# Last batch's attention output projection, mean square and hidden normalisation moved into the first trip of the expert pipeline, on all four compute engines

A Trainium2 kernel in raw Bass, reviewed for correctness before it was run.

## The reference

~~~python
import numpy as np
import jax
import jax.numpy as jnp
def _softmax(x, axis=-1):
    return jax.nn.softmax(x, axis=axis)
def _gelu(x):
    return jax.nn.gelu(x, approximate=True)
def _silu(x):
    return jax.nn.silu(x)
def _sigmoid(x):
    return jax.nn.sigmoid(x)
def _layernorm(x, axis=-1, eps=1e-05):
    m = jnp.mean(x, axis=axis, keepdims=True)
    v = jnp.var(x, axis=axis, keepdims=True)
    return (x - m) / jnp.sqrt(v + eps)
def _scatter_add(tgt, idx, src, axis=0):
    return tgt.at[idx].add(src)
def _segment_sum(src, seg, n):
    return jax.ops.segment_sum(src, seg, n)
kernel_name = 'mk_flamingo_gated_d1_seqx_r8_097795'
def setup_inputs(seed: int=0):
    np.random.seed(seed)
    _w = jnp.asarray
    def _rec_inputs():
        import jax
        import jax.numpy as jnp
        _rk = jax.random.key(seed)
        x = 7.22e-05 + 1 * jax.random.normal(jax.random.fold_in(_rk, 1), (4, 512, 128), jnp.float32)
        _lenS = 512 - jax.random.randint(jax.random.fold_in(_rk, 7), (4,), 0, max(1, 512 // 4) + 1, jnp.int32)
        _lenS2 = 32 - jax.random.randint(jax.random.fold_in(_rk, 8), (4,), 0, max(1, 32 // 4) + 1, jnp.int32)
        _ctx_1024P = jax.random.normal(jax.random.fold_in(_rk, 11), (4, 16, 128), jnp.float32)
        _ctx_1024c = jax.random.dirichlet(jax.random.fold_in(_rk, 511), 0.3 * jnp.ones((16,), jnp.float32), (4, 32))
        _ctx_1024t = jnp.einsum('bsk,bkd->bsd', _ctx_1024c, _ctx_1024P)
        _ctx_1024t = _ctx_1024t * jax.lax.rsqrt(jnp.mean(jnp.square(_ctx_1024t)) + 1e-12) * 0.953939
        ctx_1024 = 2.81802e-05 + 1.00001 * (_ctx_1024t + 0.3 * jax.random.normal(jax.random.fold_in(_rk, 611), (4, 32, 128), jnp.float32))
        _g = jax.random.normal(jax.random.fold_in(_rk, 9001), (2, 1), jnp.float32)
        _g = jnp.sign(_g) * jnp.maximum(jnp.abs(_g), 1.0) + (_g == 0) * 1.0
        g_xattn = _g[0]
        g_ffn = _g[1]
        return (x, ctx_1024, g_xattn, g_ffn)
    x, ctx_1024, g_xattn, g_ffn = _rec_inputs()
    def _L0_xattn_setup():
        import jax, jax.numpy as jnp
        import numpy as np
        B, NT, NM, C, H, FF = (8, 128, 256, 128, 8, 512)
        def _ln(x, g, b):
            m = x.mean(-1, keepdims=True)
            v = jnp.mean((x - m) ** 2, axis=-1, keepdims=True)
            return (x - m) / jnp.sqrt(v + 1e-05) * g + b
        key = jax.random.key(seed)
        ks = jax.random.split(key, 8)
        w = lambda k, shape, s=0.02: jax.random.normal(k, shape, dtype=jnp.float32) * s
        return {'tgt': jax.random.normal(ks[0], (B, NT, C), dtype=jnp.float32), 'memory': jax.random.normal(ks[1], (B, NM, C), dtype=jnp.float32), 'qkv_w': w(ks[2], (3 * C, C)), 'qkv_b': jnp.zeros((3 * C,), jnp.float32), 'sa_out_w': w(ks[3], (C, C)), 'sa_out_b': jnp.zeros((C,), jnp.float32), 'in_proj_w': w(ks[4], (3 * C, C)), 'in_proj_b': jnp.zeros((3 * C,), jnp.float32), 'mha_out_w': w(ks[5], (C, C)), 'mha_out_b': jnp.zeros((C,), jnp.float32), 'lin1_w': w(ks[6], (FF, C)), 'lin1_b': jnp.zeros((FF,), jnp.float32), 'lin2_w': w(ks[7], (C, FF)), 'lin2_b': jnp.zeros((C,), jnp.float32), 'ln1_g': jnp.ones((C,), jnp.float32), 'ln1_b': jnp.zeros((C,), jnp.float32), 'ln2_g': jnp.ones((C,), jnp.float32), 'ln2_b': jnp.zeros((C,), jnp.float32), 'ln3_g': jnp.ones((C,), jnp.float32), 'ln3_b': jnp.zeros((C,), jnp.float32)}
    _L0_xattn_all = _L0_xattn_setup()
    _L0_xattn_in = {k: v for k, v in _L0_xattn_all.items() if k in ('qkv_w', 'qkv_b', 'sa_out_w', 'sa_out_b', 'in_proj_w', 'in_proj_b', 'mha_out_w', 'mha_out_b', 'lin1_w', 'lin1_b', 'lin2_w', 'lin2_b', 'ln1_g', 'ln1_b', 'ln2_g', 'ln2_b', 'ln3_g', 'ln3_b')}
    del _L0_xattn_all
    def _L0_ffn_setup():
        import jax, jax.numpy as jnp
        import numpy as np
        H, KVH, HD, D = (8, 2, 128, 128)
        E, TOPK, FFN = (8, 2, 448)
        THETA, EPS = (1000000.0, 1e-05)
        NBITS, GS = (4, 128)
        QMAX = float(2 ** NBITS - 1)
        NEG = -1e+30
        def qgroup(w):
            shp = w.shape
            w2 = w.reshape(-1, GS)
            wmax = jnp.max(w2, -1, keepdims=True)
            wmin = jnp.min(w2, -1, keepdims=True)
            scales = jnp.clip(wmax - wmin, 1e-05, None) / QMAX
            base = jnp.clip(jnp.round(-wmin / scales), 0.0, QMAX)
            wq = (jnp.clip(jnp.round(w2 / scales) + base, 0.0, QMAX) - base) * scales
            return wq.reshape(shp)
        def rms(x, g):
            return x * jax.lax.rsqrt(jnp.mean(x * x, -1, keepdims=True) + EPS) * g
        def rot_half(x):
            h = x.shape[-1] // 2
            return jnp.concatenate([-x[..., h:], x[..., :h]], axis=-1)
        key = jax.random.key(seed)
        ks = jax.random.split(key, 12)
        B, S = (2, 128)
        n = lambda k, s: 0.02 * jax.random.normal(k, s, dtype=jnp.float32)
        return {'hidden_states': jax.random.normal(ks[0], (B, S, D), dtype=jnp.float32), 'w_q': n(ks[1], (H * HD, D)), 'w_k': n(ks[2], (KVH * HD, D)), 'w_v': n(ks[3], (KVH * HD, D)), 'w_o': n(ks[4], (D, H * HD)), 'g1': jnp.ones((D,), jnp.float32), 'g2': jnp.ones((D,), jnp.float32), 'w_gate': n(ks[5], (E, D)), 'w1': n(ks[6], (E, FFN, D)), 'w3': n(ks[7], (E, FFN, D)), 'w2': n(ks[8], (E, D, FFN))}
    _L0_ffn_all = _L0_ffn_setup()
    _L0_ffn_in = {k: v for k, v in _L0_ffn_all.items() if k in ('w_q', 'w_k', 'w_v', 'w_o', 'g1', 'g2', 'w_gate', 'w1', 'w3', 'w2')}
    del _L0_ffn_all
    return {'x': x, 'ctx_1024': ctx_1024, 'g_xattn': g_xattn, 'g_ffn': g_ffn, 'L0_xattn_qkv_w': _L0_xattn_in['qkv_w'], 'L0_xattn_qkv_b': _L0_xattn_in['qkv_b'], 'L0_xattn_sa_out_w': _L0_xattn_in['sa_out_w'], 'L0_xattn_sa_out_b': _L0_xattn_in['sa_out_b'], 'L0_xattn_in_proj_w': _L0_xattn_in['in_proj_w'], 'L0_xattn_in_proj_b': _L0_xattn_in['in_proj_b'], 'L0_xattn_mha_out_w': _L0_xattn_in['mha_out_w'], 'L0_xattn_mha_out_b': _L0_xattn_in['mha_out_b'], 'L0_xattn_lin1_w': _L0_xattn_in['lin1_w'], 'L0_xattn_lin1_b': _L0_xattn_in['lin1_b'], 'L0_xattn_lin2_w': _L0_xattn_in['lin2_w'], 'L0_xattn_lin2_b': _L0_xattn_in['lin2_b'], 'L0_xattn_ln1_g': _L0_xattn_in['ln1_g'], 'L0_xattn_ln1_b': _L0_xattn_in['ln1_b'], 'L0_xattn_ln2_g': _L0_xattn_in['ln2_g'], 'L0_xattn_ln2_b': _L0_xattn_in['ln2_b'], 'L0_xattn_ln3_g': _L0_xattn_in['ln3_g'], 'L0_xattn_ln3_b': _L0_xattn_in['ln3_b'], 'L0_ffn_w_q': _L0_ffn_in['w_q'], 'L0_ffn_w_k': _L0_ffn_in['w_k'], 'L0_ffn_w_v': _L0_ffn_in['w_v'], 'L0_ffn_w_o': _L0_ffn_in['w_o'], 'L0_ffn_g1': _L0_ffn_in['g1'], 'L0_ffn_g2': _L0_ffn_in['g2'], 'L0_ffn_w_gate': _L0_ffn_in['w_gate'], 'L0_ffn_w1': _L0_ffn_in['w1'], 'L0_ffn_w3': _L0_ffn_in['w3'], 'L0_ffn_w2': _L0_ffn_in['w2']}
def reference(x, ctx_1024, g_xattn, g_ffn, L0_xattn_qkv_w, L0_xattn_qkv_b, L0_xattn_sa_out_w, L0_xattn_sa_out_b, L0_xattn_in_proj_w, L0_xattn_in_proj_b, L0_xattn_mha_out_w, L0_xattn_mha_out_b, L0_xattn_lin1_w, L0_xattn_lin1_b, L0_xattn_lin2_w, L0_xattn_lin2_b, L0_xattn_ln1_g, L0_xattn_ln1_b, L0_xattn_ln2_g, L0_xattn_ln2_b, L0_xattn_ln3_g, L0_xattn_ln3_b, L0_ffn_w_q, L0_ffn_w_k, L0_ffn_w_v, L0_ffn_w_o, L0_ffn_g1, L0_ffn_g2, L0_ffn_w_gate, L0_ffn_w1, L0_ffn_w3, L0_ffn_w2):
    import jax
    import jax.numpy as jnp
    def _L0_xattn_ref(tgt, memory, qkv_w, qkv_b, sa_out_w, sa_out_b, in_proj_w, in_proj_b, mha_out_w, mha_out_b, lin1_w, lin1_b, lin2_w, lin2_b, ln1_g, ln1_b, ln2_g, ln2_b, ln3_g, ln3_b):
        import jax, jax.numpy as jnp
        import numpy as np
        B, NT, NM, C, H, FF = (8, 128, 256, 128, 8, 512)
        def _ln(x, g, b):
            m = x.mean(-1, keepdims=True)
            v = jnp.mean((x - m) ** 2, axis=-1, keepdims=True)
            return (x - m) / jnp.sqrt(v + 1e-05) * g + b
        Bx, N, Cx = tgt.shape
        qkv = tgt @ qkv_w.T + qkv_b
        q, k, v = jnp.split(qkv, 3, axis=-1)
        scores = jnp.einsum('bnc,bmc->bnm', q, k) * jnp.sqrt(jnp.float32(Cx))
        diag = jnp.eye(N, dtype=bool)
        scores = jnp.where(diag[None, :, :], scores, -jnp.inf)
        attn = jax.nn.softmax(scores, axis=-1)
        sa = jnp.einsum('bnm,bmc->bnc', attn, v) @ sa_out_w.T + sa_out_b
        x = _ln(tgt + sa, ln1_g, ln1_b)
        d = Cx // H
        wq, wk, wv = jnp.split(in_proj_w, 3, axis=0)
        bq, bk, bv = jnp.split(in_proj_b, 3, axis=0)
        qh = (x @ wq.T + bq).reshape(Bx, N, H, d).transpose(0, 2, 1, 3)
        kh = (memory @ wk.T + bk).reshape(Bx, -1, H, d).transpose(0, 2, 1, 3)
        vh = (memory @ wv.T + bv).reshape(Bx, -1, H, d).transpose(0, 2, 1, 3)
        a = jax.nn.softmax(jnp.einsum('bhnd,bhmd->bhnm', qh, kh) / jnp.sqrt(jnp.float32(d)), axis=-1)
        ca = jnp.einsum('bhnm,bhmd->bhnd', a, vh).transpose(0, 2, 1, 3).reshape(Bx, N, Cx)
        ca = ca @ mha_out_w.T + mha_out_b
        x = _ln(x + ca, ln2_g, ln2_b)
        ff = jax.nn.relu(x @ lin1_w.T + lin1_b) @ lin2_w.T + lin2_b
        return _ln(x + ff, ln3_g, ln3_b)
    def _L0_ffn_ref(hidden_states, w_q, w_k, w_v, w_o, g1, g2, w_gate, w1, w3, w2):
        import jax, jax.numpy as jnp
        import numpy as np
        H, KVH, HD, D = (8, 2, 128, 128)
        E, TOPK, FFN = (8, 2, 448)
        THETA, EPS = (1000000.0, 1e-05)
        NBITS, GS = (4, 128)
        QMAX = float(2 ** NBITS - 1)
        NEG = -1e+30
        def qgroup(w):
            shp = w.shape
            w2 = w.reshape(-1, GS)
            wmax = jnp.max(w2, -1, keepdims=True)
            wmin = jnp.min(w2, -1, keepdims=True)
            scales = jnp.clip(wmax - wmin, 1e-05, None) / QMAX
            base = jnp.clip(jnp.round(-wmin / scales), 0.0, QMAX)
            wq = (jnp.clip(jnp.round(w2 / scales) + base, 0.0, QMAX) - base) * scales
            return wq.reshape(shp)
        def rms(x, g):
            return x * jax.lax.rsqrt(jnp.mean(x * x, -1, keepdims=True) + EPS) * g
        def rot_half(x):
            h = x.shape[-1] // 2
            return jnp.concatenate([-x[..., h:], x[..., :h]], axis=-1)
        B, S, _ = hidden_states.shape
        T = B * S
        xn = rms(hidden_states, g1)
        q = (xn @ qgroup(w_q).T).reshape(B, S, H, HD).transpose(0, 2, 1, 3)
        k = (xn @ qgroup(w_k).T).reshape(B, S, KVH, HD).transpose(0, 2, 1, 3)
        v = (xn @ qgroup(w_v).T).reshape(B, S, KVH, HD).transpose(0, 2, 1, 3)
        k = qgroup(k)
        pos = jnp.arange(S, dtype=jnp.float32)
        inv = 1.0 / THETA ** (jnp.arange(0, HD, 2, dtype=jnp.float32) / HD)
        freqs = pos[:, None] * inv[None, :]
        emb = jnp.concatenate([freqs, freqs], axis=-1)
        cos = jnp.cos(emb)[None, None]
        sin = jnp.sin(emb)[None, None]
        q = q * cos + rot_half(q) * sin
        k = k * cos + rot_half(k) * sin
        rep = H // KVH
        k = jnp.repeat(k, rep, axis=1)
        v = jnp.repeat(v, rep, axis=1)
        v = qgroup(v)
        scores = jnp.einsum('bhqd,bhkd->bhqk', q, k) / np.float32(np.sqrt(HD))
        causal = jnp.tril(jnp.ones((S, S), dtype=bool))
        scores = jnp.where(causal[None, None], scores, NEG)
        attn = jax.nn.softmax(scores, axis=-1)
        o = jnp.einsum('bhqk,bhkd->bhqd', attn, v).transpose(0, 2, 1, 3).reshape(B, S, H * HD)
        h = hidden_states + o @ qgroup(w_o).T
        hn = rms(h, g2).reshape(T, D)
        logits = hn @ w_gate.T
        probs = jax.nn.softmax(logits, axis=-1)
        tv, ti = jax.lax.top_k(probs, TOPK)
        tv = tv / jnp.sum(tv, axis=-1, keepdims=True)
        rw = jnp.zeros((T, E), hn.dtype).at[jnp.arange(T)[:, None], ti].set(tv)
        moe = jnp.zeros((T, D), hn.dtype)
        for e in range(E):
            up = jax.nn.silu(hn @ qgroup(w1[e]).T) * (hn @ qgroup(w3[e]).T)
            moe = moe + rw[:, e:e + 1] * (up @ qgroup(w2[e]).T)
        return h + moe.reshape(B, S, D)
    x = x + jnp.tanh(g_xattn[0]) * _L0_xattn_ref(_layernorm(x, axis=-1), ctx_1024, L0_xattn_qkv_w, L0_xattn_qkv_b, L0_xattn_sa_out_w, L0_xattn_sa_out_b, L0_xattn_in_proj_w, L0_xattn_in_proj_b, L0_xattn_mha_out_w, L0_xattn_mha_out_b, L0_xattn_lin1_w, L0_xattn_lin1_b, L0_xattn_lin2_w, L0_xattn_lin2_b, L0_xattn_ln1_g, L0_xattn_ln1_b, L0_xattn_ln2_g, L0_xattn_ln2_b, L0_xattn_ln3_g, L0_xattn_ln3_b)
    x = x + jnp.tanh(g_ffn[0]) * _L0_ffn_ref(_layernorm(x, axis=-1), L0_ffn_w_q, L0_ffn_w_k, L0_ffn_w_v, L0_ffn_w_o, L0_ffn_g1, L0_ffn_g2, L0_ffn_w_gate, L0_ffn_w1, L0_ffn_w3, L0_ffn_w2)
    return x
_drawn_inputs = setup_inputs
def setup_inputs(seed=0):
    import zlib
    import numpy as np
    out = dict(_drawn_inputs(seed))
    spreads = {'L0_xattn_qkv_b': (0.0, 0.8),
     'L0_xattn_sa_out_b': (0.0, 0.1),
     'L0_xattn_in_proj_b': (0.0, 0.8),
     'L0_xattn_mha_out_b': (0.0, 0.1),
     'L0_xattn_lin1_b': (0.0, 0.57),
     'L0_xattn_lin2_b': (0.0, 0.1),
     'L0_xattn_ln1_g': (1.0, 0.2),
     'L0_xattn_ln1_b': (0.0, 0.1),
     'L0_xattn_ln2_g': (1.0, 0.2),
     'L0_xattn_ln2_b': (0.0, 0.1),
     'L0_xattn_ln3_g': (1.0, 0.2),
     'L0_xattn_ln3_b': (0.0, 0.1),
     'L0_ffn_g1': (1.0, 0.6),
     'L0_ffn_g2': (1.0, 0.6)}
    factors = {'ctx_1024': 6.048,
     'L0_xattn_in_proj_w': 4.905,
     'L0_xattn_mha_out_w': 4.219,
     'L0_ffn_w_q': 8.0,
     'L0_ffn_w_k': 8.0,
     'L0_ffn_w_gate': 6.899,
     'L0_ffn_w1': 5.951,
     'L0_ffn_w3': 5.918,
     'L0_ffn_w2': 5.925}
    for name, (base, spread) in spreads.items():
        noise = np.random.default_rng([zlib.crc32(name.encode()), seed]).standard_normal(out[name].shape)
        drawn = base * np.exp(spread * noise) if base else spread * noise
        out[name] = jnp.asarray(drawn.astype(out[name].dtype))
    for name, factor in factors.items():
        out[name] = (out[name] * factor).astype(out[name].dtype)
    return out
~~~

## The kernel before

This version passed the check below.

Parts that the change does not touch are left out, as marked.

~~~python
from contextlib import ExitStack
import numpy as np
import concourse.bass as bass
from concourse import mybir
ALU = mybir.AluOpType
ACT = mybir.ActivationFunctionType
AX_X = mybir.AxisListType.X
F32 = mybir.dt.float32
F32R = mybir.dt.float32r
BF16 = mybir.dt.bfloat16
U32 = mybir.dt.uint32
U16 = mybir.dt.uint16
P = 128
B, S, D = 4, 512, 128
NT = S // P
NM = 32
XH = 8
XM = XH * NM
XHALF = XM // P
FF = 512
FJ = FF // P
H, KVH = 8, 2
REP = H // KVH
E_, FFN = 8, 448
FT = E_ * FFN // P
PAIR = 2 * FFN // P
NPAIR = E_ // 2
EPS = 1e-5
QMAX = 15.0
MAGIC = 12582912.0
NEG = -1e30
G = B * H
LAG = 2
O_SLOTS = H + LAG
NT2 = NT // 2
NQ0 = H + 2 * KVH + H
Q_WQ, Q_WKV, Q_WO = 0, H, H + 2 * KVH
Q_W1, Q_W3, Q_W2 = NQ0, NQ0 + FT, NQ0 + 2 * FT
NQ = NQ0 + 3 * FT
PK = {}
# ... lines 41 to 45 left out
PK_W = _at
CS = {}
# ... lines 48 to 53 left out
CS_W = _at
E_AT = [0, P, 3 * P, 6 * P]
E_W = 10 * P
PT_AT = [0, 4 * P, 7 * P, 9 * P]
PT_N = [4 * P, 3 * P, 2 * P, 2 * P]
PT_W = 11 * P
W2_RANGE_AT = (6, 7, 8, 14, 15, 16, 17)
ROUTE_AT = (H + 7, 2 * H + 7, 3 * H + 7)
RWT_AT = (2 * H + 4, 3 * H + 4, 4 * H)
SCORE_BANKS = ((2, ((1, 0),)), (0, ((3, 0),)), (1, ((2, 0), (0, 3 * P))))
PT_BANKS = ((3, ((0, 0),)), (4, ((1, 0), (3, 3 * P))), (2, ((2, 2 * P),)))
# ... lines 65 to 72 left out
def block_kernel(nc, x_in, cst_in, pack_in, rows_in, raw0_in, raw1_in, raw2_in, raw3_in, rope_in, mask_in,
                 out, rw_dram):
    with ExitStack() as ctx:
        def sem(name):
            return ctx.enter_context(nc.semaphore(name))
        def sb(scope, name, shape, dt=F32):
            return scope.enter_context(nc.sbuf_tensor(name, shape, dt))
        X = sb(ctx, "x_res", [P, B * NT, D])
        CST = sb(ctx, "consts", [P, CS_W])
# ... lines 82 to 96 left out
        Z = sb(ctx, "z_norm", [P, B, NT, D])
# ... lines 98 to 102 left out
        ROPE = sb(ab, "rope", [P, 4, S])
        MASK_BITS = sb(ab, "mask", [P, 2 * P], U16)
        MASK = MASK_BITS[:, :].bitcast(BF16)
        qrot = sb(ab, "q_scale_swapped", [P, H])
        sa = ExitStack()
        PACK = sb(sa, "pack", [P, PK_W])
        ROWS = sb(sa, "rows", [1, D])
# ... lines 110 to 113 left out
        EA = sb(sa, "xprobs_ff", [P, B, FJ * S])
# ... lines 115 to 120 left out
        VO = sb(sa, "v_out", [P, B, XHALF, D])
# ... lines 122 to 136 left out
        KVY = sb(sbk, "kv_y", [P, NT, 2 * KVH, P])
# ... lines 138 to 145 left out
        EB = sb(sbk, "probs", [P, 3, E_W])
# ... lines 147 to 152 left out
        ab.close()
        up_hi = sb(ctx, "up_hi", [P, 4, S], F32R)
        up_lo = sb(ctx, "up_lo", [P, 4, S], F32R)
        accT = sb(ctx, "moeT", [P, S])
        AB_BYTES = 4 * (H * (D + D // 2) + 2 * 2 * KVH * P + 4 * S + P + H)
        KEPT_BYTES = 4 * (O_SLOTS * S + D + 14 * NT * E_ + NT * E_ + S)
        sb(ctx, "kept", [P, (AB_BYTES + KEPT_BYTES) // 4 - 9 * S])
        RWB = sb(ctx, "rw_bcast", [P, E_, S])
        W2T_hi = sb(ctx, "w2T_hi", [P, FT, D], F32R)
        W2T_lo = sb(ctx, "w2T_lo", [P, FT, D], F32R)
        sil = sb(ctx, "silu", [P, 2, S])
        up = sb(ctx, "up", [P, 2, S])
        wexp = sb(ctx, "weighted", [P, S])
        bank = [ctx.enter_context(nc.psum_tensor(f"bank{i}", [P, 512], F32)) for i in range(8)]
# ... lines 167 to 188 left out
        QG = [(0, NQ0), (Q_W1, FT), (Q_W3, FT), (Q_W2, FT)]
# ... lines 190 to 212 left out
        t3_s, xnhi_s, xnlo_s, kv_mm, kvraw_s, kvpar_s, kvy_s, kvclip_s, vy_s, vclip_s, vint_s, krope_s, krope_dve, kt_mm, kT_s = (sem(n) for n in
            ("T3_done", "xnT_hi_ready", "xnT_lo_ready", "kv_done", "kv_copied", "kv_params", "kv_scaled", "keys_clipped",
             "values_scaled", "values_clipped", "values_ready", "k_rope_ready", "k_rope_ready_dve", "kT_done", "kT_ready"))
        q_mm, qcs_s, q_s, qk_s, rowmax_s, exp_s, rinv_s, probs_s, pt_s, pthi_s, ptlo_s, pv_s, o_s = (sem(n) for n in
            ("q_done", "q_cos_sin", "q_ready", "scores_done", "rowmax_ready", "exp_done", "inv_sum_ready",
             "probs_ready", "probsT_done", "probsT_hi_ready", "probsT_lo_ready", "pv_done", "oT_ready"))
# ... lines 219 to 225 left out
        w2t_s, w2hi_s, w2lo_s = sem("w2T_done"), sem("w2T_hi_ready"), sem("w2T_lo_ready")
        gu_s, silu_s, up_s, uphi_s, uplo_s, down_s, comb_e, acc_s, moeT_s, fin_s = (sem(n) for n in
            ("gate_up_done", "silu_ready", "up_ready", "up_hi_ready", "up_lo_ready", "down_done",
             "expert_weighted", "moe_added", "moe_transposed", "final_ready"))
# ... lines 230 to 251 left out
        WU_A, WU_B, WU_C = NQ0 // 4, (NQ0 + FT) // 4, FT // 4
# ... lines 253 to 263 left out
        WT_U = WU_B + WU_C
        WT_SPLIT = Q_WKV // 4
# ... lines 266 to 290 left out
        GU_GRANT = 4
        EXP_GRANT = 2
# ... lines 293 to 305 left out
        def _(sp):
# ... lines 307 to 320 left out
            for b in range(B):
                sp.wait_ge(rwT_s, b + 1)
                sp.dma_start(rw_dram[b], rwT[:, :]).then_inc(rw_stored, 16)
                if b == B - 2:
                    sp.wait_ge(q_mm, 2 * G)
                    sp.wait_ge(rw_stored, 16)
                    sp.dma_start(RWB[:, :, :], rw_dram[0].partition_broadcast(P)).then_inc(rw_loaded, 16)
            with sp.Fori(1, B) as b:
                sp.wait_ge(rw_stored, 16 * b + 16)
                sp.wait_ge(comb_e, b * E_ + EXP_GRANT)
# ... lines 331 to 339 left out
        def _(pe):
# ... lines 341 to 462 left out
            def prep_kT(b, kv):
# ... lines 464 to 467 left out
                transpose_tiles(bank[6], lambda t: KVY[:, t, kv, :]).then_inc(kt_mm, 1)
            def post_H(b, f):
                pe.wait_ge(o_s, (b + 1) * H)
                misc_free(h_s, 2 * b + f + 1)
                for t in range(NT2):
# ... lines 473 to 476 left out
                ins.then_inc(wo_s, 1)
            def post_T4(b, bk=bank[6]):
                pe.wait_ge(hn_s, b + 1)
                if b < B - 1:
# ... lines 481 to 539 left out
            def pv(g):
# ... lines 541 to 546 left out
                if g:
                    pe.wait_ge(o_s, g)
                for kt in range(NT):
                    w = Vint[:, b % 2, kt, h // REP, :]
# ... lines 551 to 575 left out
                prep_kv(0, t)
            q_half(0, 0)
            q_half(0, 1)
            for kv in range(KVH):
                prep_kT(0, kv)
            pe.wait_ge(x2_s, B)
            for g in range(G + LAG):
                b, hs = divmod(g, H)
                if g + 1 < G:
                    q_half(g + 1, 0)
                if g >= LAG:
                    probs_T(g - LAG, 0)
                    probs_T(g - LAG, 1)
                if g < G:
                    scores(g, 0, 1)
                if g >= LAG:
                    probs_T(g - LAG, 2)
                if b + 1 < B:
                    if hs == 0:
                        prep_T3(b + 1)
                    elif hs <= 3:
                        prep_kv(b + 1, (0, 2, 3)[hs - 1])
                if g in RWT_AT:
                    post_rwT(RWT_AT.index(g))
                if g < G:
                    scores(g, 1, 2)
                if g + 1 < G:
                    q_half(g + 1, 1)
                if g < G:
                    scores(g, 2, 3)
                if b + 1 < B and hs == 1:
                    prep_kv(b + 1, 1)
                if 1 <= b < B:
                    if hs in (LAG, LAG + 1):
                        post_H(b - 1, hs - LAG)
                    {4: post_T4, 5: post_logits}.get(hs, lambda b_: None)(b - 1)
                if b + 1 < B and hs == H - 1:
                    prep_kT(b + 1, 0)
                if 1 <= b < B and hs == 0:
                    prep_kT(b, 1)
                for n in w2_uses(g):
                    w2_T(n)
                if g >= LAG:
                    pv(g - LAG)
            post_H(B - 1, 0)
            post_H(B - 1, 1)
            def gate_up(b, j):
                pe.wait_ge(up_s, b * FT + (gu_last(j) + 1 + GU_GRANT))
                for k, w in ((0, W1T), (1, W3T)):
                    dst = bank[2 * gu_slot(j) + k][:, :]
                    pe.matmul(dst, w[:, j, :], hnT_hi[:, bass.ds(b, 1), :], start=True, stop=False)
                    ins = pe.matmul(dst, w[:, j, :], hnT_lo[:, bass.ds(b, 1), :], start=False, stop=True)
                ins.then_inc(gu_s, 1)
            def down(b, j):
                k, s = divmod(j, PAIR)
                pe.wait_ge(uplo_s, b * FT + (j + 1))
                jobs = []
                if s <= 3:
                    jobs.append((2 * k, slice(0, P if s < 3 else 64), s == 0, s == 3))
                if s >= 3:
                    jobs.append((2 * k + 1, slice(64 if s == 3 else 0, P), s == 3, s == PAIR - 1))
                for e, rows, first, last in jobs:
                    if first:
                        pe.wait_ge(comb_e, b * E_ + (e - 2 + 1 + EXP_GRANT))
                        if e == 1:
                            pe.wait_ge(fin_s, b + 1)
                    dst = bank[6 + e % 2][:, :]
                    r = j % 4
                    pe.matmul(dst, W2T_hi[rows, j, :], up_hi[rows, r, :], start=first, stop=False)
                    pe.matmul(dst, W2T_hi[rows, j, :], up_lo[rows, r, :], start=False, stop=False)
                    ins = pe.matmul(dst, W2T_lo[rows, j, :], up_hi[rows, r, :], start=False, stop=last)
                ins.then_inc(down_s, 1)
            def moe_T(b):
                pe.wait_ge(acc_s, b * (E_ - 1) + (E_ - 1))
                transpose_tiles(bank[7], lambda t: tok(accT, t)).then_inc(moeT_s, 1)
            pe.wait_ge(w2lo_s, W2_USES)
            for j in range(FT):
                gate_up(0, j)
                if j == 2:
                    pe.wait_ge(o_s, G)
                    post_T4(B - 1, bank[7])
                    pe.wait_ge(h_s, 2 * B)
                if j >= 3:
                    down(0, j - 3)
                if j == 4:
                    post_logits(B - 1, bank[7])
                if j == PAIR + 5:
                    pe.wait_ge(comb_e, 2 + EXP_GRANT)
                    post_rwT(B - 1, bank[7])
                    pe.wait_ge(rwT_s, B)
            with pe.Fori(1, B) as b:
                for j in range(FT):
                    gate_up(b, j)
                    if j < 3:
                        down(b - 1, FT - 3 + j)
                    else:
                        down(b, j - 3)
                    if j == 5:
                        moe_T(b - 1)
            for j in range(FT - 3, FT):
                down(B - 1, j)
            moe_T(B - 1)
        @block.vector
        def _(dve):
            own = Tally(dve, vec_own)
            def stats(k, b, src, ready=stats_s):
                idx = B * k + b
                for t in range(NT):
                    ins = dve.bn_stats(bnst[:, idx % 2, t, :], src(t))
                own.step(ins)
                own.wait()
                for t in range(NT):
                    ins = dve.bn_aggr(mv[:, idx * NT + t, :], bnst[:, idx % 2, t, :])
                own.step(ins)
                own.wait()
                dve.tensor_scalar(veps[:, idx * NT:(idx + 1) * NT], mv[:, idx * NT:(idx + 1) * NT, 1], EPS, None,
                                  ALU.add).then_inc(ready, 1)
            def normalise(k, b, src):
                idx = B * k + b
                dve.wait_ge(rstd_s, idx + 1)
                dve.wait_ge(stats_s, idx + 1)
                for t in range(NT):
                    c = idx * NT + t
                    ins = dve.tensor_scalar(Z[:, b, t, :], src(t), mv[:, c, 0:1], rstd[:, c:c + 1],
                                            ALU.subtract, ALU.mult)
                ins.then_inc(z_s, 1)
            def layer_norm(k, wait, src, between=lambda b: None):
                for b in range(B + 1):
                    if b < B:
                        wait(b)
# ... lines 706 to 709 left out
            def quant_params(mx, mn, scl, inv, lo, hi, tmp):
                own.wait()
                own.step(dve.tensor_tensor(tmp, mx, mn, ALU.subtract))
                own.wait()
                own.step(dve.tensor_scalar(scl, tmp, 1e-5, 1.0 / QMAX, ALU.max, ALU.mult))
# ... lines 715 to 753 left out
            def read_weights_T(u0, n):
                for u in range(u0, u0 + n):
                    kind, dst = wt_dst(u)
                    src = tiles(bank[4 + u % 4])
                    if u == WT_SPLIT:
                        dve.wait_ge(wt_act, wt_read_counts(u)[0])
                        dve.tensor_tensor(dst[1], src, dst[0].bitcast(F32), ALU.subtract).then_inc(wt_dve, 1)
                    elif not wt_by_act(u):
                        dve.wait_ge(wt_s, u + 1)
# ... lines 763 to 788 left out
            for b in range(B + 1):
                if b < B:
# ... lines 791 to 796 left out
                    for half in range(2):
                        ins = dve.tensor_tensor(
                            EA[:, b, half * 2 * XM:(half + 1) * 2 * XM].rearrange("p (t h m) -> p (t h) m", t=2, m=NM),
                            bank_of(half, b)[:, :].rearrange("p (g m) -> p g m", m=NM),
                            xmx[:, b, 2 * half:2 * half + 2, :].rearrange("p t h -> p (t h)").unsqueeze(2)
                            .to_broadcast([P, 2 * XH, NM]), ALU.subtract)
                    ins.then_inc(xsub_s, 1)
                if b >= 1:
# ... lines 805 to 817 left out
            def after_mlp(b):
# ... lines 819 to 822 left out
                for t in range(NT):
                    c = idx * NT + t
                    ins = dve.scalar_tensor_tensor(tok(qxT[:, b, :], t), tok(bank_of(0, b), t), mv[:, c, 0:1],
                                                   Gt[:, :], ALU.subtract, ALU.mult)
                ins.then_inc(gated_s, 1)
                dve.wait_ge(gated_s, b + 1)
# ... lines 829 to 834 left out
            def norm_x2(b):
                dve.wait_ge(comb_s, b + 1)
                dve.wait_ge(stats4_s, b + 1)
                for t in range(NT):
                    i = b * NT + t
                    ins = dve.tensor_scalar(Z[:, b, t, :], X[:, i, :], mv[:, 4 * B * NT + i, 0:1],
                                            rms_t[:, 0, i:i + 1], ALU.subtract, ALU.mult)
                ins.then_inc(xn_s, 1)
            def prep_T3(b):
                dve.wait_ge(xnhi_s, b + 1)
                dve.scalar_tensor_tensor(xnT_lo[:, b, :], bank[6][:, :], cs("g1"), xnT_hi[:, b, :].bitcast(F32),
                                         ALU.mult, ALU.subtract).then_inc(xnlo_s, 1)
            def prep_kv(b, t, n):
                i = b * NT + t
# ... lines 849 to 858 left out
            def w2_lo(n):
                k, upper = divmod(n, 2)
                dve.wait_ge(w2hi_s, n + 1)
                for ins in w2_parts(k, upper, lambda rows, dst, src: dve.tensor_tensor(
                        w2v(W2T_lo, rows, dst), src, w2v(W2T_hi, rows, dst).bitcast(F32), ALU.subtract)):
                    pass
                ins.then_inc(w2lo_s, 1)
# ... lines 866 to 896 left out
            def probsT_lo(g, part):
# ... lines 898 to 900 left out
                for kt, at in parts:
# ... lines 902 to 904 left out
                    ins = dve.scalar_tensor_tensor(PTl[:, c:c + w], bank[bk][:, at:at + w],
                                                   kvscl[:, v:v + 1], PTh[:, c:c + w].bitcast(F32),
                                                   ALU.mult, ALU.subtract)
                ins.then_inc(ptlo_s, 1)
            def post_H(b, f):
                dve.wait_ge(wo_s, 2 * b + f + 1)
                dve.wait_ge(hid_s, b + 1)
                hb = Hres[:, b * NT + f * NT2:b * NT + (f + 1) * NT2, :]
                dve.tensor_tensor(hb, tiles(bank[6], NT2), hb, ALU.add).then_inc(h_s, 1)
            def mean_square(b):
                dve.wait_ge(h_s, 2 * b + 2)
                for t in range(NT):
# ... lines 917 to 923 left out
                ins.then_inc(hms_s, 1)
            def post_T4(b):
                dve.wait_ge(hnhi_s, b + 1)
                dve.scalar_tensor_tensor(hnT_lo[:, b, :], bank[7 if b == B - 1 else 6][:, :], cs("g2"), hnT_hi[:, b, :].bitcast(F32),
                                         ALU.mult, ALU.subtract).then_inc(hnlo_s, 1)
            def post_logits(b):
                dve.wait_ge(lg_s, b + 1)
                lg = bank[7 if b == B - 1 else 6][:, 0:NT * E_].rearrange("p (t e) -> p t e", e=E_)
                own.step(dve.tensor_reduce(Lg[:, 0, :, 0], lg, AX_X, ALU.max))
                own.wait()
                dve.tensor_tensor(Lg[:, 1, :, :], lg, Lg[:, 0, :, 0:1].to_broadcast([P, NT, E_]), ALU.subtract)\
                   .then_inc(lsub_s, 1)
            def route(b):
# ... lines 937 to 1005 left out
                dve.wait_ge(vy_s, t + 1)
                for n in range(KVH, 2 * KVH):
                    c = t * 2 * KVH + n
                    ins = dve.tensor_scalar(KVY[:, t, n, :], KVY[:, t, n, :], kvtmp[:, c:c + 1], kvhi[:, c:c + 1],
                                            ALU.max, ALU.min)
                ins.then_inc(vclip_s, 1)
            for g in range(G + LAG):
                b, hs = divmod(g, H)
                if g + 1 < G:
                    q_cs(g + 1, 0)
                if g >= LAG:
                    probsT_lo(g - LAG, 0)
                    probsT_lo(g - LAG, 1)
                if 1 <= g <= G:
                    inv_sum(g - 1)
                if g >= LAG:
                    probsT_lo(g - LAG, 2)
                if b + 1 < B and hs == 0:
                    prep_T3(b + 1)
                if g < G:
                    row_max(g, 0, 2)
                if g + 1 < G:
                    q_cs(g + 1, 1)
                if g < G:
                    row_max(g, 2, 3)
                if b + 1 < B:
                    for t in {4: (0, 1), 5: (2,), 6: (3,)}.get(hs, ()):
                        clip_k(b + 1, t)
                if 0 <= g - 1 - W2_STEP < FT // W2G:
                    clip_w2(g - 1 - W2_STEP)
                if g in W2_RANGE_AT:
                    reduce_w2(Q_W2 + W2G * W2_RANGE_AT.index(g), W2G)
                if 1 <= b < B:
                    if hs in (LAG, LAG + 1):
                        post_H(b - 1, hs - LAG)
                        if hs > LAG:
                            mean_square(b - 1)
                    {4: post_T4, 5: post_logits}.get(hs, lambda b_: None)(b - 1)
                if g in ROUTE_AT:
                    route(ROUTE_AT.index(g))
                if b + 1 < B and hs in (2, 3):
                    prep_kv(b + 1, 2 * (hs - 2), 2)
                for n in w2_uses(g):
                    w2_lo(n)
            post_H(B - 1, 0)
            post_H(B - 1, 1)
            mean_square(B - 1)
            dve.sem_inc(up_s, GU_GRANT)
            dve.sem_inc(comb_e, EXP_GRANT)
            def weigh(b, e):
                k = e // 2
                dve.wait_ge(down_s, b * FT + (k * PAIR + (4 if e % 2 == 0 else PAIR)))
                if e == 0:
                    dve.wait_ge(rw_loaded, b * 16 + 16)
                    if not isinstance(b, int):
                        dve.wait_ge(moeT_s, b)
                    dve.tensor_tensor(accT[:, :], bank[6][:, :], RWB[:, e, :], ALU.mult).then_inc(comb_e, 1)
                    return
                if e > 1 or not isinstance(b, int):
                    dve.wait_ge(acc_s, b * (E_ - 1) + (e - 1))
                dve.tensor_tensor(wexp[:, :], bank[6 + e % 2][:, :], RWB[:, e, :], ALU.mult).then_inc(comb_e, 1)
                dve.wait_ge(comb_e, b * E_ + (e + 1 + EXP_GRANT))
                dve.tensor_tensor(accT[:, :], accT[:, :], wexp[:, :], ALU.add).then_inc(acc_s, 1)
            def final(b):
                dve.wait_ge(moeT_s, b + 1)
                dve.wait_ge(hx_s, b + 1)
                xb = X[:, bass.ds(b * NT, NT), :]
                dve.scalar_tensor_tensor(xb, tiles(bank[7]), tgate[:, 1:2], xb, ALU.mult, ALU.add)\
                   .then_inc(fin_s, 1)
            def step_C(b, j):
                dve.wait_ge(silu_s, b * FT + (j + 1))
                if j >= 2 or not isinstance(b, int):
                    dve.wait_ge(uplo_s, b * FT + (j - 1))
                dve.scalar_tensor_tensor(up[:, j % 2, :], bank[2 * gu_slot(j) + 1][:, :],
                                         qscl[:, Q_W3 + j:Q_W3 + j + 1], sil[:, j % 2, :],
                                         ALU.mult, ALU.mult).then_inc(up_s, 1)
                if j % PAIR == 6:
                    weigh(b, 2 * (j // PAIR))
                if j % PAIR == 2 and j >= PAIR:
                    weigh(b, 2 * (j // PAIR) - 1)
            for j in range(FT):
                step_C(0, j)
                if j == 0:
                    post_T4(B - 1)
                if j == 2:
                    post_logits(B - 1)
                    dve.wait_ge(lsub_s, B)
                    dve.sem_inc(fin_s, 1)
                if j == 3:
                    route(B - 1)
            with dve.Fori(1, B) as b:
                for j in range(FT):
                    step_C(b, j)
                    if j == 2:
                        weigh(b - 1, E_ - 1)
                    if j == 5:
                        final(b - 1)
            for e in (E_ - 1,):
                weigh(B - 1, e)
            final(B - 1)
        @block.scalar
        def _(act):
            def scale_weights(g, first=0):
                q0, n = QG[g]
                q0, n = q0 + first, n - first
                act.wait_ge(qpar_s, g + 1)
                for q in range(q0, q0 + n):
                    ins = act.activation(raw_tile(q), raw_tile(q), ACT.Identity, bias=cs("magic"),
                                         scale=qinv[:, q:q + 1])
                ins.then_inc(qy_s, 1)
            def read_weights_T(u0, n):
                for u in range(u0, u0 + n):
                    if not wt_by_act(u):
                        continue
                    kind, dst = wt_dst(u)
                    src = tiles(bank[4 + u % 4])
                    act.wait_ge(wt_s, u + 1)
                    if kind == "int":
                        act.activation(dst, src, ACT.Identity, bias=cs("neg_magic")).then_inc(wt_act, 1)
                    elif kind == "copy":
                        act.activation(dst, src, ACT.Copy).then_inc(wt_act, 1)
                    else:
                        act.activation(dst[0], src, ACT.Copy).then_inc(wt_act, 1)
            act.wait_ge(cst_in_s, 16)
            act.activation(tgate[:, :], cs("gates"), ACT.Tanh).then_inc(tanh_s, 1)
            act.wait_ge(set_mm, 3)
            act.activation(kvx[:, 0, :], bank[6][:, 0:B * NM], ACT.Identity, bias=cs("bk")).then_inc(set_kv, 1)
            act.activation(kvx[:, 1, :], bank[6][:, P:P + B * NM], ACT.Identity, bias=cs("bv")).then_inc(set_kv, 1)
            for b in range(B):
                act.wait_ge(t0_s, b + 1)
                act.activation(tgtT[:, b, :], bank_of(0, b)[:, :], ACT.Copy).then_inc(tgtT_s, 1)
            for b in range(B):
                act.wait_ge(set_vo_mm, b + 1)
# ... lines 1139 to 1242 left out
            def read_o(g):
                b, h = divmod(g, H)
                act.wait_ge(pv_s, g + 1)
                if g >= O_SLOTS:
                    act.wait_ge(wo_s, 2 * ((g - O_SLOTS) // H + 1))
                act.activation(oT[:, g % O_SLOTS, :], bank[7][:, :], ACT.Copy).then_inc(o_s, 1)
            def post_T4(b):
                act.wait_ge(t4_s, b + 1)
                act.activation(hnT_hi[:, b, :], bank[7 if b == B - 1 else 6][:, :], ACT.Copy, scale=cs("g2")).then_inc(hnhi_s, 1)
# ... lines 1252 to 1268 left out
            for g in range(G + LAG):
                b, hs = divmod(g, H)
                for part in range(3):
                    if g >= LAG:
                        probsT_hi(g - LAG, part)
                    if part < 2 and 1 <= g <= G:
                        exps(g - 1, part + 1, part + 2)
                if b + 1 < B:
                    if hs == 0:
                        prep_T3(b + 1)
                    elif hs <= 3:
                        copy_kv(b + 1, (0, 2, 3)[hs - 1])
                if g in RWT_AT:
                    post_rwT(RWT_AT.index(g))
                if g < G:
                    exps(g, 0, 1)
                if b + 1 < B and hs == 1:
                    copy_kv(b + 1, 1)
                if 1 <= b < B:
                    {4: post_T4, 5: post_exp}.get(hs, lambda b_: None)(b - 1)
                if b + 1 < B and hs == H - 1:
                    prep_kT(b + 1, 0)
                if 1 <= b < B and hs == 0:
                    prep_kT(b, 1)
                if b + 1 < B:
                    for t in {3: (0, 1), 4: (2,), 5: (3,)}.get(hs, ()):
                        scale_kv(b + 1, t)
                if 0 <= g - W2_STEP < FT // W2G:
                    scale_w2(g - W2_STEP)
                for n in w2_uses(g):
                    w2_hi(n)
                if g >= LAG:
                    read_o(g - LAG)
            act.wait_ge(pv_s, G)
            act.wait_ge(ptlo_s, 3 * G)
            def step_C(b, j):
                act.wait_ge(gu_s, b * FT + (j + 1))
                act.wait_ge(up_s, b * FT + (j - 1 + GU_GRANT))
                act.activation(sil[:, j % 2, :], bank[2 * gu_slot(j)][:, :], ACT.Silu,
                               scale=qscl[:, Q_W1 + j:Q_W1 + j + 1]).then_inc(silu_s, 1)
            def split_hi(b, j):
                act.wait_ge(up_s, b * FT + (j + 1 + GU_GRANT))
                if j >= 4 or not isinstance(b, int):
                    act.wait_ge(down_s, b * FT + (j - 3))
                act.activation(up_hi[:, j % 4, :], up[:, j % 2, :], ACT.Copy).then_inc(uphi_s, 1)
            for j in range(FT):
                step_C(0, j)
                if j == 0:
                    post_T4(B - 1)
                if j:
                    split_hi(0, j - 1)
                if j == 2:
                    post_exp(B - 1)
                if j == PAIR + 5:
                    post_rwT(B - 1)
            split_hi(0, FT - 1)
            with act.Fori(1, B) as b:
                for j in range(FT):
                    step_C(b, j)
                    if j:
                        split_hi(b, j - 1)
                split_hi(b, FT - 1)
        @block.gpsimd
        def _(pool):
            own = Tally(pool, pool_own)
            pool.memset(nhalf[:, :], -0.5).then_inc(nhalf_s, 1)
            pool.memset(RAW1[:, 0:D // 2], 0.0).then_inc(nhalf_s, 1)
            pool.memset(brow[:, :], 0.0).then_inc(row0_s, 1)
            pool.memset(ONES0[:, :], 0.0).then_inc(row0_s, 1)
            pool.wait_ge(row0_s, 2)
            pool.memset(ONES0[0:1, :], 1.0).then_inc(row0_s, 1)
            pool.wait_ge(nhalf_s, 2)
            def inv_std(k, b, stats=stats_s, ready=rstd_s, first=0):
                idx = B * k + b
                c = slice(idx * NT, (idx + 1) * NT)
                pool.wait_ge(stats, idx + 1 - first)
                pool.tensor_tensor(rstd[:, c], veps[:, c], nhalf[:, :], ALU.pow).then_inc(ready, 1)
            def dequant(q0, n, ready):
                for q in range(q0, q0 + n):
                    ins = pool.tensor_scalar(raw_tile(q), raw_tile(q), -MAGIC, qscl[:, q:q + 1], ALU.add, ALU.mult)
                ins.then_inc(ready, 1)
            for b in range(B):
                inv_std(0, b)
            def scale(q0, n):
                for q in range(q0, q0 + n):
                    ins = pool.tensor_scalar(raw_tile(q), raw_tile(q), qinv[:, q:q + 1], MAGIC, ALU.mult, ALU.add)
                return ins
            for b in range(B):
                inv_std(1, b)
            for b in range(B):
                pool.wait_ge(xrs_s, b + 1)
                e = EA[:, b, 0:NT * XM].rearrange("p (g m) -> p g m", m=NM)
                pool.tensor_tensor(e, e, xrs[:, b, :].unsqueeze(2).to_broadcast([P, NT * XH, NM]), ALU.mult)\
                    .then_inc(xp_s, 1)
            pool.wait_ge(qclip_s, 1)
            dequant(Q_WKV, NQ0 - H, qdeq_s)
# ... lines 1365 to 1442 left out
            def probs(g):
# ... lines 1444 to 1447 left out
                ins.then_inc(probs_s, 1)
            def post_hn(b):
                i = slice(b * NT, (b + 1) * NT)
                pool.wait_ge(hms_s, b + 1)
                own.step(pool.tensor_scalar(rms_t[:, 5, i], rms_t[:, 1, i], 1.0 / D, EPS, ALU.mult, ALU.add))
                own.wait()
                pool.tensor_tensor(rms_t[:, 1, i], rms_t[:, 5, i], nhalf[:, :], ALU.pow).then_inc(hrms_s, 1)
                pool.wait_ge(hrms_s, b + 1)
                for t in range(NT):
                    n = b * NT + t
                    ins = pool.tensor_scalar(Z[:, b, t, :], Hres[:, n, :], rms_t[:, 1, n:n + 1], 1.0,
                                             ALU.mult, ALU.mult)
                ins.then_inc(hn_s, 1)
                h, xb = Hres[:, i, :], X[:, i, :]
                pool.wait_ge(hn_s, b + 1)
                own.step(pool.tensor_scalar(h, h, tgate[:, 1:2], 1.0, ALU.mult, ALU.mult))
                own.wait()
                pool.tensor_tensor(xb, xb, h, ALU.add).then_inc(hx_s, 1)
            for t in range(NT2):
                prep_k(0, t)
            q_sum(0)
            for g in range(G + 1):
                b, hs = divmod(g, H)
                if g:
                    probs(g - 1)
                if g + 1 < G:
                    q_sum(g + 1)
                if 1 <= b <= B - 1 and hs == LAG + 1:
                    post_hn(b - 1)
                if b + 1 < B:
                    for t in {4: (0, 1), 5: (2,), 6: (3,)}.get(hs, ()):
                        prep_k(b + 1, t)
                if 1 <= b < B and hs == 1:
                    hidden(b - 1)
                if g == G:
                    hidden(B - 1)
                if 0 <= g - 2 - W2_STEP < FT // W2G:
                    pool.wait_ge(w2clip_s, g - 1 - W2_STEP)
                    dequant(Q_W2 + (g - 2 - W2_STEP) * W2G, W2G, w2deq_s)
                if b + 1 < B:
                    for t in {6: (0,), 7: (1, 2)}.get(hs, ()):
                        prep_v(b + 1, t)
                if b < B:
                    for t in range(NT) if g == 0 else (NT - 1,) if hs == 0 else ():
                        prep_v(b, t)
            post_hn(B - 1)
            with pool.Fori(0, B) as b:
                for j in range(FT):
                    pool.wait_ge(uphi_s, b * FT + (j + 1))
                    pool.tensor_tensor(up_lo[:, j % 4, :], up[:, j % 2, :],
                                       up_hi[:, j % 4, :].bitcast(F32), ALU.subtract).then_inc(uplo_s, 1)
def _layout(a):
    f = np.float32
    cat = np.concatenate
    pack = np.zeros((P, PK_W), f)
    inT = a["L0_xattn_in_proj_w"].T
    parts = {
        "wv_nat": a["L0_xattn_qkv_w"][2 * D:3 * D], "sa_outT": a["L0_xattn_sa_out_w"].T,
        "wqT": inT[:, 0:D], "wkT": inT[:, D:2 * D], "wvT": inT[:, 2 * D:], "mha_outT": a["L0_xattn_mha_out_w"].T,
        "memT": a["ctx_1024"].reshape(B * NM, D).T,
        "swap": np.roll(np.eye(P, dtype=f), P // 2, axis=1),
        "ln3g": np.broadcast_to(a["L0_xattn_ln3_g"], (P, D)), "ln3b": np.broadcast_to(a["L0_xattn_ln3_b"], (P, D)),
        "lin1T": a["L0_xattn_lin1_w"].T,
        "lin2T": a["L0_xattn_lin2_w"].T.reshape(FJ, P, D).transpose(1, 0, 2).reshape(P, FJ * D),
    }
    for name, value in parts.items():
        pack[:, PK[name][0]:PK[name][1]] = value
    cst = np.zeros((P, CS_W), f)
    cols = {
        "ident": np.eye(P, dtype=f), "iota8": np.broadcast_to(np.arange(E_, dtype=f), (P, E_)),
        "wgT": a["L0_ffn_w_gate"].T,
        "blk": (np.arange(P)[:, None] // (D // XH) == np.arange(XH)[None, :]).astype(f),
        "bv_sa": a["L0_xattn_qkv_b"][2 * D:, None],
        "bq": a["L0_xattn_in_proj_b"][0:D, None], "bk": a["L0_xattn_in_proj_b"][D:2 * D, None],
        "bv": a["L0_xattn_in_proj_b"][2 * D:, None],
        "ln1g": a["L0_xattn_ln1_g"][:, None], "ln1b": a["L0_xattn_ln1_b"][:, None],
        "ln2g": a["L0_xattn_ln2_g"][:, None], "ln2b": a["L0_xattn_ln2_b"][:, None],
        "lin1b": a["L0_xattn_lin1_b"].reshape(FJ, P).T,
        "g1": a["L0_ffn_g1"][:, None], "g2": a["L0_ffn_g2"][:, None],
        "mha_b": a["L0_xattn_mha_out_b"][:, None], "lin2_b": a["L0_xattn_lin2_b"][:, None],
        "gates": np.broadcast_to(cat([a["g_xattn"], a["g_ffn"]]), (P, 2)),
        "magic": np.full((P, 1), MAGIC, f), "neg_magic": np.full((P, 1), -MAGIC, f),
    }
    for name, value in cols.items():
        cst[:, CS[name][0]:CS[name][1]] = value
    rows = a["L0_xattn_sa_out_b"][None]
    def tiles_of(w):
        return w.reshape(-1, P, D).transpose(1, 0, 2)
    raw0 = cat([tiles_of(a["L0_ffn_w_q"]), tiles_of(a["L0_ffn_w_k"]), tiles_of(a["L0_ffn_w_v"]),
                a["L0_ffn_w_o"].reshape(D, H, D)], axis=1).reshape(P, NQ0 * P)
    raw1 = tiles_of(a["L0_ffn_w1"].reshape(E_ * FFN, D)).reshape(P, FT * P)
    raw2 = tiles_of(a["L0_ffn_w3"].reshape(E_ * FFN, D)).reshape(P, FT * P)
    raw3 = a["L0_ffn_w2"].reshape(NPAIR, 2, D // 2, 2 * FFN).transpose(1, 2, 0, 3).reshape(P, FT * P)
    pos = np.arange(S, dtype=f)
    inv = (f(1.0) / f(1000000.0) ** (np.arange(0, D, 2, dtype=f) / f(D))).astype(f)
# ... lines 1543 to 1554 left out
def kernel(**inputs):
    import concourse.bacc as _bacc
    from concourse import mybir as _mybir
    from concourse.bass_utils import run_bass_kernel_spmd as _run
    nc = _bacc.Bacc("TRN2", target_bir_lowering=False, num_devices=1, dynamic_dma_scratch_size=1024)
    arrays, args = {}, []
    for name, a in _layout({k: np.asarray(v) for k, v in inputs.items()}).items():
        a = np.ascontiguousarray(a)
        arrays[f"in_{name}"] = a
        args.append(nc.dram_tensor(f"in_{name}", a.shape, _mybir.dt.from_np(a.dtype), kind="ExternalInput").ap())
    o = nc.dram_tensor("out_0", (B, S, D), F32, kind="ExternalOutput").ap()
    rw = nc.dram_tensor("routing", (B, E_, S), F32, kind="Internal").ap()
# ... lines 1567 to 1570 left out
~~~

## The change

The last batch's output projection, residual add and mean square used to stand between the attention loop and the first gate/up matmul. This version grants the gate/up slots as soon as the attention loop ends. That tail now runs inside batch 0's expert trip: `post_H` after j = 2, the transpose at j = 4, the logits at j = 5, the exponentials at j = 6 and the routing at j = 7. GpSimd unrolls its first trip so that `post_hn(B - 1)` fits between two `split_lo` calls.

~~~diff
--- before.py
+++ after.py
@@ -616,10 +616,8 @@
                 for n in w2_uses(g):
                     w2_T(n)
                 if g >= LAG:
                     pv(g - LAG)
-            post_H(B - 1, 0)
-            post_H(B - 1, 1)
             def gate_up(b, j):
                 pe.wait_ge(up_s, b * FT + (gu_last(j) + 1 + GU_GRANT))
                 for k, w in ((0, W1T), (1, W3T)):
                     dst = bank[2 * gu_slot(j) + k][:, :]
@@ -651,14 +649,16 @@
             pe.wait_ge(w2lo_s, W2_USES)
             for j in range(FT):
                 gate_up(0, j)
                 if j == 2:
-                    pe.wait_ge(o_s, G)
-                    post_T4(B - 1, bank[7])
+                    post_H(B - 1, 0)
+                    post_H(B - 1, 1)
                     pe.wait_ge(h_s, 2 * B)
                 if j >= 3:
                     down(0, j - 3)
                 if j == 4:
+                    post_T4(B - 1, bank[7])
+                if j == 5:
                     post_logits(B - 1, bank[7])
                 if j == PAIR + 5:
                     pe.wait_ge(comb_e, 2 + EXP_GRANT)
                     post_rwT(B - 1, bank[7])
@@ -1046,11 +1046,8 @@
                 if b + 1 < B and hs in (2, 3):
                     prep_kv(b + 1, 2 * (hs - 2), 2)
                 for n in w2_uses(g):
                     w2_lo(n)
-            post_H(B - 1, 0)
-            post_H(B - 1, 1)
-            mean_square(B - 1)
             dve.sem_inc(up_s, GU_GRANT)
             dve.sem_inc(comb_e, EXP_GRANT)
             def weigh(b, e):
                 k = e // 2
@@ -1084,15 +1081,19 @@
                 if j % PAIR == 2 and j >= PAIR:
                     weigh(b, 2 * (j // PAIR) - 1)
             for j in range(FT):
                 step_C(0, j)
-                if j == 0:
+                if j == 2:
+                    post_H(B - 1, 0)
+                    post_H(B - 1, 1)
+                    mean_square(B - 1)
+                if j == 4:
                     post_T4(B - 1)
-                if j == 2:
+                if j == 5:
                     post_logits(B - 1)
                     dve.wait_ge(lsub_s, B)
                     dve.sem_inc(fin_s, 1)
-                if j == 3:
+                if j == 7:
                     route(B - 1)
             with dve.Fori(1, B) as b:
                 for j in range(FT):
                     step_C(b, j)
@@ -1312,13 +1313,13 @@
                     act.wait_ge(down_s, b * FT + (j - 3))
                 act.activation(up_hi[:, j % 4, :], up[:, j % 2, :], ACT.Copy).then_inc(uphi_s, 1)
             for j in range(FT):
                 step_C(0, j)
-                if j == 0:
-                    post_T4(B - 1)
                 if j:
                     split_hi(0, j - 1)
-                if j == 2:
+                if j == 4:
+                    post_T4(B - 1)
+                if j == 6:
                     post_exp(B - 1)
                 if j == PAIR + 5:
                     post_rwT(B - 1)
             split_hi(0, FT - 1)
@@ -1489,14 +1490,19 @@
                         prep_v(b + 1, t)
                 if b < B:
                     for t in range(NT) if g == 0 else (NT - 1,) if hs == 0 else ():
                         prep_v(b, t)
-            post_hn(B - 1)
-            with pool.Fori(0, B) as b:
+            def split_lo(b, j):
+                pool.wait_ge(uphi_s, b * FT + (j + 1))
+                pool.tensor_tensor(up_lo[:, j % 4, :], up[:, j % 2, :],
+                                   up_hi[:, j % 4, :].bitcast(F32), ALU.subtract).then_inc(uplo_s, 1)
+            for j in range(FT):
+                if j == 2:
+                    post_hn(B - 1)
+                split_lo(0, j)
+            with pool.Fori(1, B) as b:
                 for j in range(FT):
-                    pool.wait_ge(uphi_s, b * FT + (j + 1))
-                    pool.tensor_tensor(up_lo[:, j % 4, :], up[:, j % 2, :],
-                                       up_hi[:, j % 4, :].bitcast(F32), ALU.subtract).then_inc(uplo_s, 1)
+                    split_lo(b, j)
 def _layout(a):
     f = np.float32
     cat = np.concatenate
     pack = np.zeros((P, PK_W), f)
~~~

## The check

The check is the build for the chip, then a run in the instruction-level simulator with its race detector on. The run must end, and the outputs must be finite and agree with the reference within bounds. The ways it can end:

A. it passes
B. a data race: two accesses to the same memory (SBUF, PSUM or DRAM) that nothing orders, a PSUM bank conflict among them
C. a semaphore race: a wait that different increments can meet, or an increment or clear that is not ordered with a wait and can change what the wait sees
D. deadlock or hang: instructions wait on each other for ever, whether the build finds the cycle, the simulator stops, or the run times out
E. NaN or inf turns up in an output or on the way
F. wrong values: finite, but they differ from the reference by more than the check allows
G. a read of memory that was never written or still holds another tile's data, or an access out of bounds
H. the build refuses the kernel: no space, an operand or instruction that the hardware rules do not allow, or a check of the builder such as low-precision accumulation
I. the chip stops the program with an error

## The review, before the run

The arithmetic is unchanged; only positions in the four engine streams move. The risks are a wait cycle, a lost ordering edge, and SBUF reused too early.

**Wait cycle, traced for b = 0 (FT = 28, PAIR = 7, up_s starts at 4).** This assumes `gu_slot` rotates over banks 0-5.
- j = 0..2: the three `gate_up` calls need only the grant. DVE `step_C(0,2)` needs `silu_s` 3 and `uplo_s` 1. Pool's `split_lo(0,0)` supplies the latter, and it comes before `post_hn`.
- PE `post_H` follows `gate_up(0,2)` and needs `o_s` 32, which `read_o(31)` gives before ACT enters the expert code. Its second half needs `h_s` 7, from DVE right after `step_C(0,2)`. Then `pe.wait_ge(h_s, 2 * B)`.
- Pool does `split_lo(0,1)`, then `post_hn(B - 1)` on `hms_s` 4. DVE gives that before `step_C(0,3)`, which needs of Pool only `uplo_s` 2.
- PE j = 3, 4: `down(0,0)` and `down(0,1)` need `uplo_s` 1 and 2, both before `post_hn`. `post_T4` then needs `hn_s` 4.
- ACT j = 4: `split_hi(0,3)` needs `up_s` 8, from DVE `step_C(0,3)`. Then `t4_s` 4 comes from PE j = 4.
- DVE j = 4: `uplo_s` 3 needs `split_lo(0,2)` after `post_hn`, and `uphi_s` 3 from ACT j = 3.
- PE j = 5: `gate_up(0,5)` needs `up_s` 7, `down(0,2)` needs `uplo_s` 3, then logits. DVE j = 5 reads them and increments `fin_s`.
- PE j = 6: `down(0,3)` opens expert 1 in bank 7 and needs `fin_s` 1, already given.
- ACT `post_exp` at j = 6 needs `lsub_s` 4 from DVE j = 5. DVE `weigh(0,0)` at j = 6 needs `down_s` 4 from PE j = 6. `route` at j = 7 follows `post_exp`.
- PE j = 12: `comb_e` 4 arrives from `weigh(0,1)` at DVE j = 9, and routing is done at j = 7. No cycle.

**Bank 6.** The two `post_H` halves are separated by `misc_free`, whose call order is unchanged. Expert 0's first `down` follows `h_s` 8. Safe.

**Bank 7.** The removed `pe.wait_ge(o_s, G)` is replaced by `post_H`'s `pe.wait_ge(o_s, (b + 1) * H)`, also 32. Transpose, logits and expert 1 stay ordered by `hnhi_s`, `hnlo_s`, `lsub_s` and `fin_s`.

**Banks 0-5 under the earlier grant.** The grant no longer follows `post_H`. Before `gate_up`, PE has run `pv(G - 1)`, which consumes both halves of the transposed probabilities, and has waited for `w2lo_s`. Score readers precede the probabilities PE transposed.

**SBUF reuse.** `sil` is written after ACT's `pv_s` G and `ptlo_s` 3G waits; `up` follows `silu_s`. `up_hi`, `up_lo` and `accT` take 9·S = 4608 floats of the old `ab` area, which holds 4744. The term `H * (D + D // 2)` fits q weights with a half repeated for rotation, so the output weights appear to live elsewhere. `oT` matches `O_SLOTS * S` inside `kept`, so the late projection still reads intact data. The `D` term there fits a one-tile square scratch.

**Hres, Z, X.** `hid_s`, `h_s`, `hms_s`, `hn_s` and `hx_s`, with Pool's own waits, still chain the tail's accesses. `post_hn(B - 1)` already overlapped the expert start before, so these buffers outlive the attention scope.

**Pool loop.** An unrolled trip 0 plus `Fori(1, B)` gives the same 4·28 increments of `uplo_s`, with the same `uphi_s` thresholds.

**Slots.** `up` (2) is guarded by `uplo_s` j − 1, `sil` (2) by `up_s`, and `up_hi`/`up_lo` (4) by `down_s` j − 3. Unchanged.

**Numerics.** Same operations, operands and accumulation order.

**Least trust:** the output-projection weights and the mean-square scratch. Their allocations are not shown, and they must now survive the first writes of `sil`, `up`, `up_hi` and `up_lo`. The size bookkeeping supports that.

A 86%, B 7%, C 1%, D 3%, E 0.5%, F 1.5%, G 0.5%, H 0.4%, I 0.1%

Forecast: A

## The result

The version passed the check.

## An earlier try

An earlier version of this change deadlocked:

~~~text
DeadlockException: Deadlock detected!
simulate(): machine quiescent with 49 timeline(s) still parked — deadlock:
  core 0 I-2682: parked on DeviceAcquire { device: Engine { engine: PE, component: WAIT_STAGE }, role: OTHER, parts: DeviceParts { mask: 65535, mode: 0 } }
  core 0 I-2682: parked on SemWait { wait: SyncWait { sync_type: semaphore, id: 202, ant_name: Some("h_ready"), wait_mode: sem_ge_imm, wait_value: Some(7), wait_reg: None }, receive_overhead_ns: 29 }
  core 0 I-2683: parked on DeviceAcquire { device: Engine { engine: PE, component: WAIT_STAGE }, role: OTHER, parts: DeviceParts { mask: 65535, mode: 0 } }
  core 0 I-2684: parked on DeviceAcquire { device: Engine { engine: PE, component: WAIT_STAGE }, role: OTHER, parts: DeviceParts { mask: 65535, mode: 0 } }
  core 0 I-2685: parked on DeviceAcquire { device: Engine { engine: PE, component: WAIT_STAGE }, role: OTHER, parts: DeviceParts { mask: 65535, mode: 0 } }
  core 0 I-2686: parked on DeviceAcquire { device: Engine { engine: PE, component: WAIT_STAGE }, role: OTHER, parts: DeviceParts { mask: 65535, mode: 0 } }
[cut]
~~~

From that version to this one:

~~~diff
--- before.py
+++ after.py
@@ -1485,24 +1485,29 @@
                 if 0 <= g - 2 - W2_STEP < FT // W2G:
                     pool.wait_ge(w2clip_s, g - 1 - W2_STEP)
                     dequant(Q_W2 + (g - 2 - W2_STEP) * W2G, W2G, w2deq_s)
                 if b + 1 < B:
                     for t in {6: (0,), 7: (1, 2)}.get(hs, ()):
                         prep_v(b + 1, t)
                 if b < B:
                     for t in range(NT) if g == 0 else (NT - 1,) if hs == 0 else ():
                         prep_v(b, t)
-            post_hn(B - 1)
-            with pool.Fori(0, B) as b:
+            def split_lo(b, j):
+                pool.wait_ge(uphi_s, b * FT + (j + 1))
+                pool.tensor_tensor(up_lo[:, j % 4, :], up[:, j % 2, :],
+                                   up_hi[:, j % 4, :].bitcast(F32), ALU.subtract).then_inc(uplo_s, 1)
+            for j in range(FT):
+                if j == 2:
+                    post_hn(B - 1)
+                split_lo(0, j)
+            with pool.Fori(1, B) as b:
                 for j in range(FT):
-                    pool.wait_ge(uphi_s, b * FT + (j + 1))
-                    pool.tensor_tensor(up_lo[:, j % 4, :], up[:, j % 2, :],
-                                       up_hi[:, j % 4, :].bitcast(F32), ALU.subtract).then_inc(uplo_s, 1)
+                    split_lo(b, j)
 def _layout(a):
     f = np.float32
     cat = np.concatenate
     pack = np.zeros((P, PK_W), f)
     inT = a["L0_xattn_in_proj_w"].T
     parts = {
         "wv_nat": a["L0_xattn_qkv_w"][2 * D:3 * D], "sa_outT": a["L0_xattn_sa_out_w"].T,
         "wqT": inT[:, 0:D], "wkT": inT[:, D:2 * D], "wvT": inT[:, 2 * D:], "mha_outT": a["L0_xattn_mha_out_w"].T,
         "memT": a["ctx_1024"].reshape(B * NM, D).T,
~~~

## Which parts matter

Each of these was run through the same check:

- the change without its part at lines 620 to 621 (from `post_H(B - 1, 0)`) of the kernel before: deadlocked ("DeadlockException: Deadlock detected! / simulate(): machine quiescent with 54 timeline(s) still parked — deadlock: /   core 0 I-2666: parked on DeviceAcquire { device: Engine { engine: PE, component: WAIT_STAGE }, role: OTHER, parts: DeviceParts { mask: 65535, mode: 0 } }")
- the change without its part at lines 655 to 656 (from `pe.wait_ge(o_s, G)`) of the kernel before: deadlocked ("DeadlockException: Deadlock detected! / simulate(): machine quiescent with 25 timeline(s) still parked — deadlock: /   core 0 I-2664: parked on DeviceAcquire { device: Engine { engine: PE, component: WAIT_STAGE }, role: OTHER, parts: DeviceParts { mask: 65535, mode: 0 } }")
- the change without its part at lines 1316 to 1498 (from `if j == 0:`) of the kernel before: deadlocked ("DeadlockException: Deadlock detected! / simulate(): machine quiescent with 50 timeline(s) still parked — deadlock: /   core 0 I-2682: parked on DeviceAcquire { device: Engine { engine: PE, component: WAIT_STAGE }, role: OTHER, parts: DeviceParts { mask: 65535, mode: 0 } }")

## Why

The operations and counts are as before. The risk was a circular wait through the first expert trip, because the tail's producers and consumers now sit between pipeline steps that also wait on each other. Below, b = 0 and B = 4.

**GpSimd position (earlier try).** DVE runs `post_H(B - 1, 0)` after `step_C(0,2)`. At j = 2 that step waits for `uplo_s` 1, which is `split_lo(0,0)`. The earlier try ran `post_hn(B - 1)` before any `up_lo` work. Pool then waited for `hms_s` 4, given by `mean_square(B - 1)` after `step_C(0,2)`, while DVE waited for Pool's first subtraction, which lay behind `post_hn`. PE, past its first half, was parked on `h_ready` at 7, the printed wait. The unrolled trip places `split_lo(0,0)` and `split_lo(0,1)` before `post_hn`, so DVE gets through. By trace, `post_hn` must also come before `split_lo(0,4)`: that needs `gate_up(0,5)`, which lies behind PE's `post_T4` and its `hn_s` 4. Those bounds are not run beyond the earlier try.

**PE position.** Without the removal at lines 620 to 621, PE meets both old `post_H` calls before `gate_up(0,0)`. The second half needs bank 6 read, `h_s` 7, by DVE's `post_H`, which follows `step_C(0,2)`. DVE already stops at `step_C(0,0)` for `silu_s` 1, ACT stops for `gu_s` 1, and `gate_up(0,0)` lies behind PE's wait. The numbers fit: one `w2lo_s` wait plus three `gate_up` calls of one wait and four matmuls make 16, the distance from I-2666 to I-2682, if each wait is numbered.

**PE replacement.** Without the part at lines 655 to 656, no `post_H(B - 1, …)` remains on PE. DVE's `post_H` waits for `wo_s` 7, which nobody gives. PE stops in `post_T4` on `hn_s` 4, since Pool never gets `hms_s` 4.

**ACT position.** The third run restores the old ACT and Pool code together. ACT's `post_T4` after `step_C(0,0)` waits for `t4_s` 4, from PE after both `post_H` halves. PE needs DVE past `step_C(0,2)`, and DVE stops at `step_C(0,1)` for `silu_s` 2, which ACT has not reached. The old Pool order would block too, as the earlier try shows. ACT alone restored is not run.

**Bank 7.** `post_T4` overwrites the last PV output; `pe.wait_ge(o_s, (b + 1) * H)` in `post_H` waits for 32, as the removed wait did. Expert 1 starts at `down(0,3)`, on PE j = 6, behind `fin_s` 1. DVE gives that at j = 5 after `dve.wait_ge(lsub_s, B)`. Giving it at DVE j = 6 instead would deadlock by trace: `weigh(0, 0)` waits for `down_s` 4, which is `down(0,3)`. Not run.

**Bank 6.** `pe.wait_ge(h_s, 2 * B)` stands before `down(0,0)`, so both halves are read first.

**Unsettled.** DVE's old `post_H` position is not run alone. `gate_up` now reaches banks 0 to 5 without the tail in between; that order rests on PE's earlier waits, among them those in `pv`, partly left out, and `pe.wait_ge(w2lo_s, W2_USES)`. The places of the output weights and the mean-square scratch are also left out. For the banks and these places, the passing run with its race detector is the evidence.

## On a chip

The grant `dve.sem_inc(up_s, GU_GRANT)` now directly follows the attention loop, without the `post_H` waits before it; the Trainium skill's page "PSUM — Partial Sum Buffer" says that semaphore operations run on the sequencer and do not show that earlier engine work has completed. So on a chip the safety of banks 0 to 5 rests on PE's own earlier waits rather than on the grant. No chip run or timing is shown.

## The review in hindsight

The forecast was right. The deciding step was tracing all four engines through j = 0..12 with numbers, and in it the line that Pool's `split_lo(0,0)` supplies `uplo_s` 1 "and it comes before `post_hn`". That order is exactly what the earlier try lacked.

The weights concern this version alone, whose wait order the review had traced. The review put its least trust in unseen SBUF allocations and gave B 7% against D 3%, while other versions, the earlier try and all three runs with a part left out, deadlocked. Having found the load-bearing order, it did not ask how far each moved call could shift; that would have shown that the wait cycle was the narrow place. Its argument for banks 0 to 5 is plausible, and it noted that the grant no longer follows `post_H`; it did not add that a standalone `sem_inc` does not show that earlier engine work has completed unless a wait or a drain before it covers that work.

## What to carry to other kernels

When a tail is moved into a running pipeline, list for each engine the last step it must have issued before the moved call and the first step that must come after, then check every engine's stream for that window. Move all participating engines together: here restoring either of two PE parts, or the ACT and Pool parts, or leaving Pool's call before its loop, each deadlocked. A helper engine with only one small call in the tail can close the cycle, because its other work feeds the steps before that call.
